# A change to a kernel

A Trainium2 kernel in Tile for eight cores. Each change is traced through the code before it is run; then its result is given, and at the end why.

## The inputs

From the reference program:

~~~python
kernel_name = 'mk_macaron_d1_jaxref_r4_6fc6ba'
~~~

The reference program's inputs, by name, type and shape, before any split over the cores:

~~~text
L0_attn_x: bfloat16 [16, 512, 256]
L0_attn_q_w1: bfloat16 [256, 256]
L0_attn_q_b1: bfloat16 [256]
L0_attn_q_w2: bfloat16 [256, 256]
L0_attn_q_b2: bfloat16 [256]
L0_attn_k_w1: bfloat16 [256, 256]
L0_attn_k_b1: bfloat16 [256]
L0_attn_k_w2: bfloat16 [256, 256]
L0_attn_k_b2: bfloat16 [256]
L0_attn_v_w: bfloat16 [256, 256]
L0_attn_v_b: bfloat16 [256]
L0_attn_g_w: bfloat16 [256, 256]
L0_attn_g_b: bfloat16 [256]
L0_attn_p_w: bfloat16 [256, 256]
L0_attn_p_b: bfloat16 [256]
L0_ffn_router_weight: bfloat16 [16, 256]
L0_ffn_e_bias: bfloat16 [16]
L0_ffn_gate_w: bfloat16 [16, 128, 256]
L0_ffn_up_w: bfloat16 [16, 128, 256]
L0_ffn_down_w: bfloat16 [16, 256, 128]
L0_ffn_sh_gate_w: bfloat16 [256, 256]
L0_ffn_sh_up_w: bfloat16 [256, 256]
L0_ffn_sh_down_w: bfloat16 [256, 256]
~~~

## The kernel

This version passes the check below.

~~~python
from contextlib import ExitStack, nullcontext
import concourse.bass as bass
from concourse import mybir
from concourse.replica_groups import get_cc_xor_peer_info
BF = mybir.dt.bfloat16
F32 = mybir.dt.float32
ACT = mybir.ActivationFunctionType
ALU = mybir.AluOpType
AX = mybir.AxisListType
ENG = mybir.EngineType
NB = 2
T = 4
E = 16
NU = 18
EPS = 1e-5
SIG1 = 0.2689414213699951
def input_shard_spec():
    return {"L0_attn_x": (("core_a", "core_b", "hbm"), None, None)}
def kernel(tc, ins, outs):
    Kernel(tc, ins, outs[0]).run()
class Kernel:
    def __init__(self, tc, ins, out):
        self.tc, self.nc, self.ins, self.out = tc, tc.nc, ins, out
    def run(self):
        tc = self.tc
        with (
            tc.sbuf_pool(name="const", bufs=1) as cp,
            tc.sbuf_pool(name="work", bufs=2) as wp,
            tc.psum_pool(name="ps", bufs=2) as pp,
            tc.tile_pool(name="dr", bufs=1, space=bass.MemoryType.DRAM) as dp,
        ):
            self.cp, self.wp, self.pp, self.dp = cp, wp, pp, dp
            self.setup()
            self.body()
    def behind(self, ins):
        return self.tc.issue_after(ins) if ins is not None else nullcontext()
    def misc(self, shape, dt, name):
        return self.pp.tile(shape, dt, name=name, tag="m", bufs=2)
    def setup(self):
        nc, cp, ins = self.nc, self.cp, self.ins
        g = lambda k: ins["L0_ffn_" + k]
        a = lambda k: ins["L0_attn_" + k]
        x = ins["L0_attn_x"]
        self.x = [cp.tile([128, T, 256], BF, name=f"x{b}") for b in range(NB)]
        xv = [x[b].rearrange("(t p) c -> p t c", p=128) for b in range(NB)]
        nc.scalar.dma_start(out=self.x[0][:, 0:2], in_=xv[0][:, 0:2])
        nc.sync.dma_start(out=self.x[0][:, 2:4], in_=xv[0][:, 2:4])
        rw = cp.tile([16, 256], BF, name="rw")
        nc.sync.dma_start(out=rw[:], in_=g("router_weight")[:, :])
        eb = cp.tile([128, 16], BF, name="eb")
        nc.sync.dma_start(out=eb[:], in_=g("e_bias")[:].partition_broadcast(128))
        self.wg = cp.tile([128, 2, NU * 128], BF, name="wg")
        self.wu = cp.tile([128, 2, NU * 128], BF, name="wu")
        self.wd = cp.tile([128, NU, 256], BF, name="wd")
        tr = nc.sync.dma_start_transpose
        tr(out=self.wg[:, :, 0:256], in_=g("sh_gate_w")[:, :])
        tr(out=self.wu[:, :, 0:256], in_=g("sh_up_w")[:, :])
        tr(out=self.wd[:, 0:2, :], in_=g("sh_down_w")[:, :])
        nc.scalar.dma_start(out=self.x[1][:], in_=xv[1])
        for e0, e1 in ((0, 4), (4, 8), (8, 16)):
            if e0 == 8:
                br = [cp.tile([4, 128], BF, name=f"br{i}") for i in range(2)]
                for i, k in enumerate(("q_b1", "k_b1", "v_b", "g_b")):
                    nc.sync.dma_start(out=br[i // 2][2 * (i % 2):2 * (i % 2) + 2, :], in_=a(k)[:].rearrange("(c p) -> c p", p=128))
                self.b2 = cp.tile([1, 512], BF, name="b2")
                nc.sync.dma_start(out=self.b2[:, 0:256], in_=a("q_b2")[:].rearrange("(o c) -> o c", o=1))
                nc.sync.dma_start(out=self.b2[:, 256:512], in_=a("k_b2")[:].rearrange("(o c) -> o c", o=1))
                self.pb = cp.tile([128, 256], BF, name="pb")
                nc.sync.dma_start(out=self.pb[:], in_=a("p_b")[:].partition_broadcast(128))
            cols = slice((2 + e0) * 128, (2 + e1) * 128)
            tr(out=self.wg[:, :, cols], in_=g("gate_w")[e0:e1].rearrange("e i h -> (e i) h"))
            tr(out=self.wu[:, :, cols], in_=g("up_w")[e0:e1].rearrange("e i h -> (e i) h"))
            tr(out=self.wd[:, 2 + e0:2 + e1, :].rearrange("p (o e) c -> p o (e c)", o=1),
               in_=g("down_w")[e0:e1].rearrange("e o i -> (e o) i"))
        self.AT = {}
        for k in ("q_w1", "k_w1", "q_w2", "k_w2", "v_w", "g_w", "p_w"):
            t = cp.tile([128, 2, 256], BF, name="AT_" + k)
            tr(out=t[:], in_=a(k)[:, :])
            self.AT[k] = t
        self.recv = cp.tile([128, NB, 7, T, 256], BF, name="recv")
        dm = cp.tile([128, 1], F32, name="dm")
        nc.vector.memset(dm[:], 0.0)
        nc.scalar.activation(dm[:], dm[:], ACT.Silu)
        idf = cp.tile([128, 128], F32, name="idf")
        nc.gpsimd.memset(idf[:], 0.0)
        nc.gpsimd.affine_select(out=idf[:], in_=idf[:], pattern=[[-1, 128]], compare_op=ALU.not_equal,
                                fill=1.0, base=0, channel_multiplier=1)
        self.idf = idf
        self.ident = cp.tile([128, 128], BF, name="ident")
        nc.gpsimd.tensor_copy(self.ident[:], idf[:])
        self.mhalf = cp.tile([128, T], F32, name="mhalf")
        nc.vector.memset(self.mhalf[:], -0.5)
        self.cbias = cp.tile([128, 1], F32, name="cbias")
        nc.vector.memset(self.cbias[:], 0.5 - SIG1)
        self.ones = cp.tile([128, 128], BF, name="ones")
        nc.vector.memset(self.ones[:], 1.0)
        zi = cp.tile([128, 1, 16], F32, name="zi")
        nc.gpsimd.iota(zi[:], pattern=[[0, 1], [1, 16]], base=1, channel_multiplier=0,
                       allow_small_or_imprecise_dtypes=True)
        self.zs = cp.tile([128, 1, 16], F32, name="zs")
        nc.vector.tensor_scalar(self.zs[:], zi[:], 1e-30, None, ALU.mult)
        self.ebf = cp.tile([128, 1, 16], F32, name="ebf")
        nc.vector.tensor_copy(self.ebf[:, 0], eb[:])
        p = self.misc([128, 2, 16], BF, "p_rw")
        for c in range(2):
            nc.tensor.transpose(p[:, c], rw[:, c * 128:(c + 1) * 128], self.ident[0:16, 0:16])
        rwT = cp.tile([128, 2, 16], BF, name="rwT")
        nc.vector.tensor_copy(rwT[:], p[:])
        p = self.misc([128, 1, 16], F32, "p_s")
        for c in range(2):
            nc.tensor.matmul(p[:, 0], lhsT=self.ones[:], rhs=rwT[:, c], start=c == 0, stop=c == 1)
        mean = cp.tile([128, 1, 16], F32, name="rmean")
        nc.vector.tensor_scalar(mean[:], p[:], 1.0 / 256, None, ALU.mult)
        self.rwF = cp.tile([128, 2, 16], F32, name="rwF")
        nc.vector.tensor_tensor(self.rwF[:], rwT[:], mean[:].to_broadcast([128, 2, 16]), ALU.subtract)
        rh = cp.tile([128, 2, 16], BF, name="rwH")
        nc.vector.tensor_copy(rh[:], self.rwF[:])
        rl = cp.tile([128, 2, 16], BF, name="rwL")
        nc.vector.tensor_tensor(rl[:], self.rwF[:], rh[:], ALU.subtract)
        self.rwHL = (rh, rl)
        self.br = br
    def setup_attn(self):
        nc, cp = self.nc, self.cp
        p = self.misc([128, 2, 4], BF, "p_br")
        nc.tensor.transpose(p[:, 0], self.br[0][:], self.ident[0:4, 0:4])
        for k in ("v_w", "g_w"):
            t = cp.tile([128, 2, 256], BF, name="AP_" + k)
            for c in range(2):
                nc.gpsimd.tensor_copy(t[:, c].rearrange("p (o d h) -> p o h d", d=16, h=8),
                                      self.AT[k][:, c].rearrange("p (o h d) -> p o h d", d=16, h=8))
            self.AT[k] = t
        brp = cp.tile([4, 128], BF, name="brp")
        nc.vector.tensor_copy(brp[:].rearrange("p (d h) -> p d h", h=8), self.br[1][:].rearrange("p (h d) -> p d h", d=16))
        nc.tensor.transpose(p[:, 1], brp[:], self.ident[0:4, 0:4])
        self.bcol = cp.tile([128, 8], F32, name="bcol")
        nc.vector.tensor_copy(self.bcol[:], p[:].rearrange("p a b -> p (a b)"))
        pm = cp.tile([128, 128], mybir.dt.int32, name="pm")
        nc.gpsimd.iota(pm[:], pattern=[[1, 128]], base=128, channel_multiplier=-1)
        pn = cp.tile([128, 128], mybir.dt.int32, name="pn")
        nc.vector.tensor_scalar(pn[:], pm[:], 7, None, ALU.bitwise_and)
        m8 = cp.tile([128, 128], F32, name="m8")
        nc.vector.tensor_copy(m8[:], pn[:])
        self.bmask = cp.tile([128, 1, 128], F32, name="bmask")
        nc.vector.tensor_scalar(self.bmask[:, 0], m8[:], 0.0, 0.25, ALU.is_equal, ALU.mult)
    def stats(self, xs):
        nc, wp = self.nc, self.wp
        st = wp.tile([128, T, 6], F32, name="st")
        mv = wp.tile([128, T, 2], F32, name="mv", bufs=3)
        for t in range(T):
            nc.vector.bn_stats(st[:, t], xs[:, t])
        for t in range(T):
            nc.vector.bn_aggr(mv[:, t], st[:, t])
        ve = wp.tile([128, T], F32, name="ve")
        nc.vector.tensor_scalar(ve[:], mv[:, :, 1], EPS, None, ALU.add)
        rs = wp.tile([128, T, 1], F32, name="rs", bufs=3)
        nc.gpsimd.tensor_tensor(rs[:, :, 0], ve[:], self.mhalf[:], ALU.pow)
        nm = wp.tile([128, T], F32, name="nm")
        nc.vector.scalar_tensor_tensor(nm[:], mv[:, :, 0], -1.0, rs[:, :, 0], ALU.mult, ALU.mult)
        return mv, rs, nm
    def normal(self, xs, ln):
        nc = self.nc
        mv, rs, nm = ln
        xn = self.wp.tile([128, T, 256], BF, name="xn")
        for t in range(T):
            if t % 2:
                nc.scalar.activation(xn[:, t], xs[:, t], ACT.Identity, bias=nm[:, t:t + 1], scale=rs[:, t])
            else:
                nc.vector.tensor_scalar(xn[:, t], xs[:, t], mv[:, t, 0:1], rs[:, t], ALU.subtract, ALU.mult)
        return xn
    def trans(self, src, name):
        nc = self.nc
        d = self.wp.tile([128, 2, 512], BF, name=name, bufs=3)
        for c in range(2):
            p = self.misc([128, 512], BF, "p_t")
            for t in range(T):
                nc.tensor.transpose(p[:, t * 128:(t + 1) * 128], src[:, t, c * 128:(c + 1) * 128], self.ident[:])
            if c:
                nc.vector.tensor_copy(d[:, c], p[:])
            else:
                nc.scalar.copy(d[:, c], p[:])
        return d
    def pre(self, b, f, xs):
        nc, wp = self.nc, self.wp
        lnv = self.stats(xs)
        mv, rs, nm = lnv
        yield
        lg = None
        if f == 0:
            xr = self.trans(xs, "xr")
            xr = [xr[:, c] for c in range(2)]
            rw = self.rwHL
        else:
            d = wp.tile([128, 2, 512], F32, name="xrf", bufs=1)
            for v in range(2):
                p = self.misc([128, 2, 256], F32, "p_tf")
                for c in range(2):
                    for k in range(2):
                        t = 2 * v + k
                        nc.tensor.transpose(p[:, c, k * 128:(k + 1) * 128], xs[:, t, c * 128:(c + 1) * 128], self.idf[:])
                if v:
                    nc.vector.tensor_copy(d[:, :, v * 256:(v + 1) * 256], p[:])
                else:
                    nc.scalar.copy(d[:, :, v * 256:(v + 1) * 256], p[:])
            xr = [d[:, c] for c in range(2)]
            rw = (self.rwF,)
        xn = self.normal(xs, lnv)
        yield
        lg = self.misc([128, T, 16], F32, "p_lg")
        for t in range(T):
            s = slice(t * 128, (t + 1) * 128)
            ops = [(c, r) for r in rw for c in range(2)]
            for i, (c, r) in enumerate(ops):
                nc.tensor.matmul(lg[:, t], lhsT=xr[c][:, s], rhs=r[:, c], start=i == 0, stop=i == len(ops) - 1)
        xT = self.trans(xn, "xT")
        self.xT[b, f] = xT
        bc = lambda ap, n: ap.to_broadcast([128, T, n])
        tt = lambda n, sh: wp.tile([128] + sh, F32, name=n, bufs=1)
        lx = tt("lx", [T, 16])
        for t in range(T):
            nc.vector.tensor_scalar(lx[:, t], lg[:, t], rs[:, t], 1e-30, ALU.mult, ALU.add)
        sl = tt("sl", [T, 16])
        nc.scalar.activation(sl[:], lx[:], ACT.Silu)
        rx = tt("rx", [T, 16])
        nc.vector.reciprocal(rx[:], lx[:])
        ry = tt("ry", [T, 16])
        nc.vector.tensor_scalar(ry[:], rx[:], 3e38, -3e38, ALU.min, ALU.max)
        s = tt("s", [T, 16])
        nc.vector.tensor_tensor(s[:], sl[:], ry[:], ALU.mult)
        sc = tt("sc", [T, 16])
        nc.vector.tensor_tensor(sc[:], s[:], self.ebf[:].to_broadcast([128, T, 16]), ALU.add)
        s4 = sc[:].rearrange("p t (g k) -> p (t g) k", k=4)
        pq = tt("pq", [16, 2])
        nc.gpsimd.tensor_tensor(pq[:], s4[:, :, 0:2], s4[:, :, 2:4], ALU.add)
        mx = tt("mx", [16, 2])
        nc.vector.tensor_tensor(mx[:], s4[:, :, 0:2], s4[:, :, 2:4], ALU.max)
        m2 = tt("m2", [16])
        nc.vector.tensor_tensor(m2[:], mx[:, :, 0], mx[:, :, 1], ALU.add)
        p2 = tt("p2", [16])
        nc.vector.tensor_tensor(p2[:], pq[:, :, 0], pq[:, :, 1], ALU.max)
        gs = tt("gs", [T, 1, 4])
        nc.vector.tensor_tensor(gs[:].rearrange("p t o g -> p (t o g)"), m2[:], p2[:], ALU.max)
        cmp = tt("cmp", [T, 4, 4])
        nc.vector.tensor_tensor(cmp[:], gs[:].to_broadcast([128, T, 4, 4]),
                                gs[:].rearrange("p t o g -> p t g o").to_broadcast([128, T, 4, 4]), ALU.is_gt)
        cnt = tt("cnt", [16, 1])
        nc.vector.reduce_sum(cnt[:, :, 0], cmp[:].rearrange("p t g o -> p (t g) o"), axis=AX.X)
        ma = tt("ma", [16, 4])
        nc.vector.scalar_tensor_tensor(ma[:], cnt[:].to_broadcast([128, 16, 4]), 2.0, s4, ALU.is_lt, ALU.mult)
        mk = tt("mk", [T, 16])
        nc.vector.tensor_tensor(mk[:], ma[:].rearrange("p (t g) k -> p t (g k)", t=T),
                                self.zs[:].to_broadcast([128, T, 16]), ALU.subtract)
        v8 = tt("v8", [T, 8])
        for t in range(T):
            nc.vector.max(v8[:, t], mk[:, t])
        w = tt("w", [T, 16])
        den = tt("den", [T])
        for t in range(T):
            nc.vector.scalar_tensor_tensor(w[:, t], mk[:, t], v8[:, t, 3:4], s[:, t], ALU.is_ge, ALU.mult,
                                           accum_out=den[:, t:t + 1])
        dn2 = tt("dn2", [T])
        nc.vector.tensor_scalar(dn2[:], den[:], 1e-20, None, ALU.add)
        rd = tt("rd", [T, 1])
        nc.vector.reciprocal(rd[:, :, 0], dn2[:])
        cw = wp.tile([128, T, 16], BF, name="cw")
        nc.vector.scalar_tensor_tensor(cw[:], w[:], 2.5, bc(rd[:], 16), ALU.mult, ALU.mult)
        yield
        pc = self.misc([16, 512], BF, "p_c")
        for t in range(T):
            nc.tensor.transpose(pc[:, t * 128:(t + 1) * 128], cw[:, t], self.ident[:])
        cT = wp.tile([16, 512], BF, name="cT")
        nc.vector.tensor_copy(cT[:], pc[:])
        cd = self.dp.tile([16, 512], BF, name=f"cd{b}{f}")
        nc.sync.dma_start(out=cd[:], in_=cT[:])
        cb = wp.tile([128, E, 512], BF, name="cb")
        for e0, e1 in ((0, 2), (2, 4), (4, 8), (8, 16)):
            nc.sync.dma_start(out=cb[:, e0:e1].rearrange("p e t -> p (e t)"),
                              in_=cd[e0:e1].rearrange("e t -> (e t)").partition_broadcast(128))
        self.cb[b, f] = cb
        yield
    def unit_up(self, u, xT):
        nc, wp = self.nc, self.wp
        s = slice(u * 128, (u + 1) * 128)
        pg = self.pp.tile([128, 512], F32, name="pg")
        pu = self.pp.tile([128, 512], F32, name="pu")
        for c in range(2):
            nc.tensor.matmul(pg[:], lhsT=self.wg[:, c, s], rhs=xT[:, c], start=c == 0, stop=c == 1)
        for c in range(2):
            nc.tensor.matmul(pu[:], lhsT=self.wu[:, c, s], rhs=xT[:, c], start=c == 0, stop=c == 1)
        sg = wp.tile([128, 512], BF, name="sg", bufs=3)
        with self.behind(self.fence):
            self.silu = nc.scalar.activation(sg[:], pg[:], ACT.Silu).ins
        h = wp.tile([128, 512], BF, name="h", bufs=9)
        nc.vector.tensor_tensor(h[:], sg[:], pu[:], ALU.mult)
        return h
    def unit_cw(self, u, h, cb, last):
        if u < 2:
            return h
        hc = self.wp.tile([128, 512], BF, name="hc", bufs=6)
        eng = self.nc.vector if last or u % 3 == 2 else self.nc.gpsimd
        eng.tensor_tensor(hc[:], h[:], cb[:, u - 2], ALU.mult)
        return hc
    def unit_down(self, u, h, y):
        nc = self.nc
        for t in range(T):
            nc.tensor.matmul(y[:, t], lhsT=h[:, t * 128:(t + 1) * 128], rhs=self.wd[:, u],
                             start=u == 0 and t % 2 == 0, stop=u == NU - 1, skip_group_check=True)
    def resid(self, y, xs, name, dt):
        xo = self.cp.tile([128, T, 256], dt, name=name)
        for t in range(T):
            self.nc.vector.scalar_tensor_tensor(xo[:, t], y[:, t], 0.5, xs[:, t], ALU.mult, ALU.add)
        return xo
    def attn(self, b):
        nc, wp = self.nc, self.wp
        x1 = self.x1[b]
        lnv = self.stats(x1)
        x1b = wp.tile([128, T, 256], F32, name="x1b", bufs=1)
        nc.gpsimd.tensor_tensor(x1b[:], x1[:], self.pb[:].rearrange("p (o c) -> p o c", o=1).to_broadcast([128, T, 256]), ALU.add)
        yield
        xn = self.normal(x1, lnv)
        yield
        xT = self.trans(xn, "xA")
        yield
        feat = {}
        prev = [self.silu]
        def proj(i, k):
            f = wp.tile([128, 2, 512], BF, name="f_" + k, bufs=1)
            for o in range(2):
                p = self.misc([128, 512], F32, "p_f")
                for c in range(2):
                    nc.tensor.matmul(p[:], lhsT=self.AT[k][:, c, o * 128:(o + 1) * 128], rhs=xT[:, c],
                                     start=c == 0, stop=c == 1)
                with self.behind(prev[0]):
                    prev[0] = nc.scalar.activation(f[:, o], p[:], ACT.Gelu, bias=self.bcol[:, 2 * i + o:2 * i + o + 1]).ins
            feat[k] = f
        for i, k in enumerate(("q_w1", "k_w1", "v_w", "g_w")):
            proj(i, k)
        qk = wp.tile([128, T, 512], BF, name="qk", bufs=1)
        dh = lambda ap: ap.rearrange("p (c h d) -> p c d h", d=16, h=8)
        for t in range(T):
            p = self.misc([128, 512], F32, "p_qk")
            s = slice(t * 128, (t + 1) * 128)
            nc.tensor.matmul(p[:], lhsT=self.ones[0:1, :], rhs=dh(self.b2[:]), start=True, stop=False, skip_group_check=True)
            for i, (f, k) in enumerate((("q_w1", "q_w2"), ("k_w1", "k_w2"))):
                for c in range(2):
                    nc.tensor.matmul(p[:, i * 256:(i + 1) * 256], lhsT=feat[f][:, c, s], rhs=dh(self.AT[k][:, c]),
                                     start=False, stop=i == 1 and c == 1, skip_group_check=True)
            with self.behind(prev[0]):
                prev[0] = nc.scalar.activation(qk[:, t], p[:], ACT.Softplus).ins
        self.fence = prev[0]
        yield
        pa = self.misc([128, 2, 128], F32, "p_A")
        for c in range(2):
            for t in range(T):
                nc.tensor.matmul(pa[:, c], lhsT=qk[:, t, 256 + c * 128:256 + (c + 1) * 128],
                                 rhs=qk[:, t, c * 128:(c + 1) * 128], start=t == 0, stop=t == T - 1)
        am = wp.tile([128, 2, 128], BF, name="am")
        nc.vector.tensor_tensor(am[:], pa[:], self.bmask[:].to_broadcast([128, 2, 128]), ALU.mult)
        mm = wp.tile([128, 2, 128], BF, name="mm")
        nc.vector.tensor_tensor(mm[:], am[:],
                                self.ident[:].rearrange("p (o k) -> p o k", o=1).to_broadcast([128, 2, 128]), ALU.add)
        yield
        pz = self.misc([128, 2], F32, "p_z")
        for c in range(2):
            nc.tensor.matmul(pz[:, c:c + 1], lhsT=am[:, c], rhs=self.ones[:, 0:1], start=True, stop=True)
        z = wp.tile([128, 2], F32, name="z")
        nc.vector.tensor_scalar(z[:], pz[:], 256.0, None, ALU.add)
        zr = wp.tile([128, 2], F32, name="zr")
        nc.vector.reciprocal(zr[:], z[:])
        od = self.dp.tile([2, 16, 16, 8, 32], BF, name=f"od{b}")
        for c in range(2):
            p = self.misc([128, 512], F32, "p_o")
            nc.tensor.matmul(p[:], lhsT=mm[:, c], rhs=feat["v_w"][:, c], start=True, stop=True)
            og = wp.tile([128, 16, 32], BF, name="og")
            nc.vector.scalar_tensor_tensor(og[:].rearrange("p j t -> p t j"), p[:].rearrange("p (t j) -> p t j", j=16),
                                           zr[:, c:c + 1], feat["g_w"][:, c].rearrange("p (t j) -> p t j", j=16),
                                           ALU.mult, ALU.mult)
            nc.sync.dma_start(out=od[c].rearrange("j d h t -> (d h) j t"), in_=og[:])
        os_ = wp.tile([128, 2, 2, 256], BF, name="os", bufs=1)
        for jc in range(2):
            nc.sync.dma_start(out=os_[:, jc], in_=od[:, jc * 8:jc * 8 + 8].rearrange("c j d h t -> (j d) c (h t)"))
        yield
        x2 = self.cp.tile([128, T, 256], F32, name=f"x2_{b}")
        for v in range(2):
            p = self.misc([128, 2, 256], F32, "p_p")
            for k in range(2):
                for jc in range(2):
                    nc.tensor.matmul(p[:, k], lhsT=os_[:, jc, v, k * 128:(k + 1) * 128],
                                     rhs=self.AT["p_w"][:, jc], start=jc == 0, stop=jc == 1)
            nc.vector.tensor_tensor(x2[:, 2 * v:2 * v + 2], p[:], x1b[:, 2 * v:2 * v + 2], ALU.add)
        self.x2[b] = x2
    def send(self, cc, b, fin):
        nc, tc = self.nc, self.tc
        recv = self.recv[:, b]
        ov = self.out.rearrange("(r b) (t p) c -> b r p t c", b=NB, p=128)[b]
        nc.sync.dma_start(out=ov[0], in_=fin[:])
        for arm in tc.SwitchCoreId([ENG.Pool]):
            r = arm.logical % 8
            if r:
                p = get_cc_xor_peer_info(arm.logical % 128, r, node_id_4=arm.node_id_4)
                cc.remote_dma(recv[:, r - 1], fin[:], remote_sem=cc.sems[b], pid=p.peer_pid,
                              routing_id=p.peer_routing_id, dma_engine_mask=p.peer_dma_mask)
            else:
                n = 0
                for q in range(1, 8):
                    p = get_cc_xor_peer_info(arm.logical % 128 + q, q, node_id_4=arm.node_id_4)
                    n += bin(p.peer_dma_mask).count("1")
                cc.wait_entry_barrier(synchronizes=[recv])
                cc.wait_inc(cc.sems[b], n, acquire=[recv])
        for r in range(1, 8):
            (nc.sync if r % 2 or not b else nc.scalar).dma_start(out=ov[r], in_=recv[:, r - 1])
    def body(self):
        self.xT, self.cb, self.x1, self.x2 = {}, {}, {}, {}
        self.chain = {}
        self.fence = self.silu = None
        order = [(0, 0), (1, 0), (0, 1), (1, 1)]
        early = [6, 3, 6, 3]
        pend, ys = [], {}
        last_fin = -9
        with ExitStack() as stack:
            self.stack = stack
            g = self.pre(0, 0, self.x[0])
            for _ in g:
                pass
            self.at(15, self.later())
            self.at(8, self.clear(0))
            self.at(12, self.clear(1))
            g = self.pre(1, 0, self.x[1])
            for s in (3, 3, 3, 3):
                self.at(s, g)
            slot, nxt = 0, [(i, u) for i in range(4) for u in range(NU)]
            while nxt or pend or self.chain:
                for c in self.chain.pop(slot, []):
                    next(c, None)
                if nxt and order[nxt[0][0]] in self.xT:
                    i, u = nxt.pop(0)
                    pend.append((i, u, self.unit_up(u, self.xT[order[i]])))
                n = 0
                while pend and n < 2:
                    i, u, h = pend[0]
                    lag = early[i] if u < 9 else 2
                    if nxt and len(pend) <= lag:
                        break
                    if u == 0:
                        if last_fin > slot - 2:
                            break
                        ys[i] = self.pp.tile([128, T, 256], F32, name="y", bufs=1)
                    if u >= 2 and order[i] not in self.cb:
                        break
                    pend.pop(0)
                    self.unit_down(u, self.unit_cw(u, h, self.cb.get(order[i]), i == 3), ys[i])
                    n += 1
                    if u == NU - 1:
                        last_fin = slot
                        self.finish(i, slot, ys[i])
                slot += 1
    def later(self):
        self.setup_attn()
        yield
    def clear(self, b):
        for r in range(7):
            self.nc.gpsimd.memset(self.recv[:, b, r], 0.0)
        yield
    def at(self, slot, g):
        self.chain.setdefault(slot, []).append(g)
    def side(self, b):
        yield from self.attn(b)
        yield from self.pre(b, 1, self.x2[b])
    def finish(self, i, slot, y):
        b = i % 2
        if i < 2:
            self.x1[b] = self.resid(y, self.x[b], f"x1_{b}", F32)
            for _ in self.side(b):
                pass
        else:
            fin = self.resid(y, self.x2[b], f"fin{b}", BF)
            if i == 2:
                self.at(slot + 9, self.later_send(b, fin))
            else:
                self.send(self.cc, b, fin)
    def later_send(self, b, fin):
        self.cc = self.stack.enter_context(self.tc.collective(
            replica_groups=[list(range(8))], shared_outs=[self.recv[:]], sems=2))
        self.send(self.cc, b, fin)
        yield
~~~

## The check

Each version is built for the chip and then run in the instruction-level simulator with its race detector on. The run must end, and the outputs must be finite and agree with the reference within bounds. A version can fail by a data race, a semaphore race, a deadlock, NaN or inf, wrong values, a read of memory that it has not written, or a refusal by the build. The simulator fills memory that was never written with NaN and refuses most reads of bytes that still belong to an earlier tile. Tile gives a tile its slot at its first write; tiles of one tag take their slots in the order in which the code first writes them, while other ready work may be reordered; a deadlock over slots is found when the kernel is built.

## Change 1, to the kernel above

~~~diff
--- before.py
+++ after.py
@@ -4,6 +4,7 @@
 from concourse.replica_groups import get_cc_xor_peer_info
 BF = mybir.dt.bfloat16
 F32 = mybir.dt.float32
+I32 = mybir.dt.int32
 ACT = mybir.ActivationFunctionType
 ALU = mybir.AluOpType
 AX = mybir.AxisListType
@@ -81,13 +82,13 @@
         dm = cp.tile([128, 1], F32, name="dm")
         nc.vector.memset(dm[:], 0.0)
         nc.scalar.activation(dm[:], dm[:], ACT.Silu)
-        idf = cp.tile([128, 128], F32, name="idf")
-        nc.gpsimd.memset(idf[:], 0.0)
-        nc.gpsimd.affine_select(out=idf[:], in_=idf[:], pattern=[[-1, 128]], compare_op=ALU.not_equal,
-                                fill=1.0, base=0, channel_multiplier=1)
-        self.idf = idf
+        self.idf = cp.tile([128, 128], F32, name="idf")
         self.ident = cp.tile([128, 128], BF, name="ident")
-        nc.gpsimd.tensor_copy(self.ident[:], idf[:])
+        with self.tc.high_priority():
+            for t in (self.ident, self.idf):
+                nc.vector.memset(t[:], 0.0)
+                nc.gpsimd.affine_select(out=t[:], in_=t[:], pattern=[[-1, 128]], compare_op=ALU.not_equal,
+                                        fill=1.0, base=0, channel_multiplier=1)
         self.mhalf = cp.tile([128, T], F32, name="mhalf")
         nc.vector.memset(self.mhalf[:], -0.5)
         self.cbias = cp.tile([128, 1], F32, name="cbias")
@@ -264,6 +265,15 @@
         cw = wp.tile([128, T, 16], BF, name="cw")
         nc.vector.scalar_tensor_tensor(cw[:], w[:], 2.5, bc(rd[:], 16), ALU.mult, ALU.mult)
         yield
+        pn = self.misc([1, 16], F32, "p_n")
+        for t in range(T):
+            nc.tensor.matmul(pn[:], lhsT=self.ones[:, 0:1], rhs=cw[:, t], start=t == 0, stop=t == T - 1)
+        nf = wp.tile([1, 2, 16], F32, name="nf")
+        ni = wp.tile([1, 2, 16], I32, name="ni")
+        for i, n in enumerate((512, 256)):
+            nc.vector.tensor_scalar(nf[:, i], pn[:], 0.0, float(n - 1), ALU.is_gt, ALU.mult)
+        nc.vector.tensor_scalar(ni[:], nf[:], 1.0, None, ALU.add)
+        self.ni[b, f] = ni
         pc = self.misc([16, 512], BF, "p_c")
         for t in range(T):
             nc.tensor.transpose(pc[:, t * 128:(t + 1) * 128], cw[:, t], self.ident[:])
@@ -280,12 +290,13 @@
     def unit_up(self, u, xT):
         nc, wp = self.nc, self.wp
         s = slice(u * 128, (u + 1) * 128)
-        pg = self.pp.tile([128, 512], F32, name="pg")
-        pu = self.pp.tile([128, 512], F32, name="pu")
-        for c in range(2):
-            nc.tensor.matmul(pg[:], lhsT=self.wg[:, c, s], rhs=xT[:, c], start=c == 0, stop=c == 1)
-        for c in range(2):
-            nc.tensor.matmul(pu[:], lhsT=self.wu[:, c, s], rhs=xT[:, c], start=c == 0, stop=c == 1)
+        pg, pu = self.gu[self.nup % 2]
+        self.nup += 1
+        sh = lambda ap: ap if u < 2 else ap.shape_from_register(nc.tensor.shape_register(u - 2))
+        for c in range(2):
+            nc.tensor.matmul(sh(pg[:]), lhsT=self.wg[:, c, s], rhs=sh(xT[:, c]), start=c == 0, stop=c == 1)
+        for c in range(2):
+            nc.tensor.matmul(sh(pu[:]), lhsT=self.wu[:, c, s], rhs=sh(xT[:, c]), start=c == 0, stop=c == 1)
         sg = wp.tile([128, 512], BF, name="sg", bufs=3)
         with self.behind(self.fence):
             self.silu = nc.scalar.activation(sg[:], pg[:], ACT.Silu).ins
@@ -299,10 +310,18 @@
         eng = self.nc.vector if last or u % 3 == 2 else self.nc.gpsimd
         eng.tensor_tensor(hc[:], h[:], cb[:, u - 2], ALU.mult)
         return hc
+    def extents(self, b, f, i):
+        nc = self.nc
+        _, vals = nc.values_load_multi_w_load_instructions(
+            self.ni[b, f][0:1, i], engines=[ENG.PE], min_val=1, max_val=512 // (i + 1), skip_runtime_bounds_check_because="the counts are one of two constants")
+        for e in range(0, E, 4):
+            nc.tensor.move_shape([nc.tensor.shape_register(i * E + e + k) for k in range(4)],
+                                 [[(1, vals[e + k])] for k in range(4)])
     def unit_down(self, u, h, y):
         nc = self.nc
-        for t in range(T):
-            nc.tensor.matmul(y[:, t], lhsT=h[:, t * 128:(t + 1) * 128], rhs=self.wd[:, u],
+        sh = lambda ap: ap if u < 2 else ap.shape_from_register(nc.tensor.shape_register(E + u - 2))
+        for t in range(T):
+            nc.tensor.matmul(sh(y[:, t]), lhsT=h[:, t * 128:(t + 1) * 128], rhs=sh(self.wd[:, u]),
                              start=u == 0 and t % 2 == 0, stop=u == NU - 1, skip_group_check=True)
     def resid(self, y, xs, name, dt):
         xo = self.cp.tile([128, T, 256], dt, name=name)
@@ -409,6 +428,9 @@
         for r in range(1, 8):
             (nc.sync if r % 2 or not b else nc.scalar).dma_start(out=ov[r], in_=recv[:, r - 1])
     def body(self):
+        self.ni = {}
+        self.nup = 0
+        self.gu = [[self.pp.tile([128, 512], F32, name=f"p{n}{i}", bufs=1) for n in "gu"] for i in range(2)]
         self.xT, self.cb, self.x1, self.x2 = {}, {}, {}, {}
         self.chain = {}
         self.fence = self.silu = None
@@ -433,6 +455,8 @@
                     next(c, None)
                 if nxt and order[nxt[0][0]] in self.xT:
                     i, u = nxt.pop(0)
+                    if u == 2:
+                        self.extents(*order[i], 0)
                     pend.append((i, u, self.unit_up(u, self.xT[order[i]])))
                 n = 0
                 while pend and n < 2:
@@ -447,6 +471,8 @@
                     if u >= 2 and order[i] not in self.cb:
                         break
                     pend.pop(0)
+                    if u == 2:
+                        self.extents(*order[i], 1)
                     self.unit_down(u, self.unit_cw(u, h, self.cb.get(order[i]), i == 3), ys[i])
                     n += 1
                     if u == NU - 1:
~~~

### Trace

1. Hunks in order.
 - `I32` alias.
 - `idf` and `ident`: each gets a VectorE memset and a GpSimd `affine_select`, under `high_priority`.
 - `pre`: new `pn` [1,16] in PSUM tag "m"; new `nf` and `ni` [1,2,16] in the work pool (bufs=2); `self.ni[b, f]` set.
 - `unit_up`: `pg`/`pu` come from the fixed list `self.gu`; for u>=2 the moving and output shapes come from shape register u-2.
 - `extents`: 16 counts loaded on TensorE and moved to registers 0..15 or 16..31.
 - `unit_down`: for u>=2 the width comes from register 16+u-2.
 - `body`: `ni`, `nup`, four PSUM tiles, and `extents` calls at u == 2 on the up side and on the down side.

2. Constants. `nc.vector.memset(t[:], 0.0)` precedes `affine_select(out=t[:], in_=t[:], ...)` on the same tile, for bf16 and for fp32. The fill 1.0 is exact in both types. Both tiles are in SBUF, so GpSimd may touch them. The local name `idf` has no remaining reader; `pre` reads `self.idf`, which is assigned. Both tiles sit in a bufs=1 pool under their own names, so raised priority moves no slot order. Each transpose follows by a tracked read. Closed.

3. PSUM space. Before: `pg` 2 banks, `pu` 2, "m" 2, `y` 128x4x256 fp32 = 4096 bytes = 2 banks; total 8. Now pg0, pu0, pg1, pu1 at bufs=1 give 4 banks, again 8 in total. `pn` shares tag "m". Its readers are the two `tensor_scalar` calls, issued before `pc` and before any later "m" tile needs the slot, so no cycle arises. SBUF grows by 2x128 bytes for each of `nf` and `ni`, 512 bytes in all, and the pools come to about 203,000 bytes against about 212,800.

4. Are the counts right? `pn` sums `cw` over 4 token blocks: lhsT `ones[:, 0:1]` gives M=1 and rhs `cw[:, t]` gives N=16, start at t=0 and stop at t=3. `cw` is a selection mask times the sigmoid score times a positive factor, so every term is nonnegative and the sum is zero only when every bf16 weight is zero. `nf` becomes 511 or 0, and 255 or 0; adding 1.0 into int32 gives 512 or 1, and 256 or 1. `max_val=512 // (i + 1)` is 512 for i=0 and 256 for i=1. They agree, and the bounds hold. VectorE takes one PSUM input here, which is legal.

5. Is `self.ni` set before `extents` reads it? `pre` yields four times: after stats, after normal, after `cw`, and at the end. `ni` is assigned in the fourth segment, while `xT` is assigned in the third, so a gap is conceivable. For (0,0) the generator is exhausted before the loop. For (1,0) four entries at slot 3 run all four segments in that slot. For (0,1) and (1,1), `finish` runs `side(b)` to exhaustion. No unit with `xT` present lacks its `ni`.

6. Work slots of `ni`, bufs=2. The third tile, (0,1), takes the slot of (0,0). The last readers of (0,0) are `extents(0,0,0)` at up u=2 and `extents(0,0,1)` at down u=2, both coded before down u=17, which triggers `finish(0)`. The fourth tile likewise follows the reads of (1,0), before `finish(1)`. Every wait points backward in the code.

7. Are registers overwritten while still needed? Up units leave `nxt` strictly in order: i=0 u=17 is issued before i=1 u=2, so registers 0..15 change only after their last use in program order. Example: when i=1 up units start, i=0 down units are still pending by up to 3 or 6 units, but those use 16..31. `pend` is a FIFO, so down u=17 of i=0 precedes down u=2 of i=1. The two banks of registers exist for exactly this lag. For e=0,4,8,12 the `move_shape` calls cover 16i+0..16i+15; `unit_up` at u=17 reads 15 and `unit_down` reads 31. Units 0 and 1 use the full access pattern and need none. Whether the builder keeps register writes ordered with matmuls under rescheduling is not printed, nor is the number of registers.

8. What do the unwritten columns of `pg` hold? Suppose expert 0 (u=2) is idle on core data of i=0: N=1, so column 0 is written and 1..511 are not, but `activation(sg[:], pg[:], ...)` reads all 512. `nup` is 0 for u=0 and 1 for u=1, and both write all 512 columns of `gu[0]` and `gu[1]`. So u=2, with nup=2, finds in `gu[0]` unit 0's finite products. NU=18 is even, so each later i again refreshes both pairs at u=0 and u=1. As the tiles are fixed rather than rotated, the bytes still belong to the same tile. The old code's fresh tile per unit would have made this a foreign read; the list closes it.

9. Written-bits. The c=0 matmul with start clears bits over the whole bank; the Trainium skill's PSUM page states that only bits are cleared and that bytes not written keep their data, readable by ScalarE and VectorE. The c=1 matmul adds only in column 0, whose bit c=0 has set. Stale columns thus stay finite.

10. Does stale data reach the output? h = silu(stale) x stale is finite at the size of a normal unit. `hc = h x cb[:, u-2]`, with cb exactly zero for all 512 tokens of an idle expert, so hc is zero. In `unit_down`, lhsT is hc and the width is 1 of 256: y column 0 gains 0, and the other 255 gain nothing, which equals adding zero. For an active expert the width is 256 and nothing differs. `stop` at u=17 may cover one column only; PSUM rules give last_mm no effect, and `skip_group_check=True` is given. `start` occurs only at u=0, at full width, with t=0 and t=2 opening the two banks and t=1, t=3 overwriting cleared columns.

11. Ordering around the fixed PSUM tiles. Unit n+2's matmul into `gu[n%2]` overwrites bytes read by unit n's Silu and VectorE product. These are accesses to one tile, tracked by history, so the matmul waits for both readers. The register-shaped access is declared on the full `pg[:]`, so its range covers any run-time width. `h` still comes with bufs=9, unchanged.

12. TensorE's register load waits for VectorE's `ni`, which waits for the `pn` matmuls, coded earlier on TensorE; no loop forms.

13. Weighing. The riskiest new access is the full-width read of `pg`/`pu` after a one-column matmul; it closes on `pg, pu = self.gu[self.nup % 2]` together with the full-width units 0 and 1, and on the zero in `cb`. What remains is the builder's limits and ordering for shape registers, which no printed line shows failing. The forecast is a pass.

Verdict before the run: it passes the check (chance of passing: 77 in 100).

### Result

The version passed the check.

## Why change 1 passed

A near version read memory that it had not written, or went out of bounds:

~~~text
concourse.bass_interp.WorkerFailure: Worker process crashed during simulation: 1 (exit code 1), 2 (exit code 1), 3 (exit code 1), 4 (exit code 1), 5 (exit code 1), 6 (exit code 1), 7 (exit code 1), 8 (exit code 1)
Worker 1 raised RuntimeError: Attempt to read data for psum tensor pg_557 (id: 25) accessed memory that's potentially conflicting with
- pg_399 (line 293, id: 14)
(The other workers' errors are in this exception's `raised`, and on stderr.)
~~~

From that version to this one:

~~~diff
--- before.py
+++ after.py
@@ -291,6 +291,6 @@
         nc, wp = self.nc, self.wp
         s = slice(u * 128, (u + 1) * 128)
-        pg = self.pp.tile([128, 512], F32, name="pg")
-        pu = self.pp.tile([128, 512], F32, name="pu")
+        pg, pu = self.gu[self.nup % 2]
+        self.nup += 1
         sh = lambda ap: ap if u < 2 else ap.shape_from_register(nc.tensor.shape_register(u - 2))
         for c in range(2):
@@ -430,4 +430,6 @@
     def body(self):
         self.ni = {}
+        self.nup = 0
+        self.gu = [[self.pp.tile([128, 512], F32, name=f"p{n}{i}", bufs=1) for n in "gu"] for i in range(2)]
         self.xT, self.cb, self.x1, self.x2 = {}, {}, {}, {}
         self.chain = {}
~~~

The break could most easily come in `unit_up`. For u >= 2 the shape register can cut a matmul to one column, yet `nc.scalar.activation(sg[:], pg[:], ACT.Silu)` and the product with `pu[:]` read all 512.

The line that keeps this right is `pg, pu = self.gu[self.nup % 2]`, with the list built once at bufs=1. Units 0 and 1 skip the register and write both pairs at full width. `NU = 18` is even, so every pass starts the same way. A later idle unit therefore reads finite older products of the same tile. The skill's PSUM page adds that a first matmul clears bits and leaves unwritten bytes as they were. The slice `cb[:, u - 2]`, all zero for that expert, then makes `hc` zero, and the narrow `unit_down` adds zero.

The near version made a fresh `pg` and `pu` tile in each unit. Its message, a read of `pg_557` meeting bytes of `pg_399`, fits that: the new tile owned only the columns it wrote, and the rest still belonged to an earlier `pg`. That an idle expert's unit made the read is likely; the message gives no unit or column. The deciding rule, that most reads of bytes that still belong to an earlier tile are refused, comes from the stated check and the message.

The trace in hindsight. The forecast was right. Step 8 decided it: fixed tiles plus full-width units 0 and 1, with the rotating tiles named as the failing alternative, which the near run confirms. Step 10 closes the values.

Step 5 holds: `at(s, g)` for (3, 3, 3, 3) gives four `next` calls at slot 3, which run all four segments. Step 7's doubt about register ordering and count, and step 13's builder limits, rested on lines not printed; the pass settles them for the build and simulator only, and no chip run is shown. Step 3's "about 203,000 bytes" is given without a sum on the page; the growth of 512 bytes recounts correctly. One step is false in part: step 7 has down units of i=0 pending by up to 3 or 6 when the up units of i=1 start, and says that the two register banks exist for exactly this lag. From u=9 on the lag is 2, and down u=17 of i=0 is issued before `extents` runs at up u=2 of i=1. Two banks are needed because up and down units of one pass interleave with different counts, 512 or 1 against 256 or 1. The step's conclusion, that no register changes before its last use, stands.

To carry over. When a matmul's width comes from a register but its readers keep the full width, check that the same tile was earlier written at full width, and that what the stale columns yield is multiplied by an exact zero.
